# A change to a kernel

A Trainium2 kernel in raw Bass. Each change is traced through the code before it is run; then its result is given, and at the end why.

## The inputs

From the reference program:

~~~python
kernel_name = 'mk_dlrm_tower_d1_rec_r8_e8f1c6'
~~~

The reference program's inputs, by name, type and shape:

~~~text
dense_ctx: float32 [512, 16]
ids: int32 [512, 27]
tbl_0: float32 [1000, 128]
tbl_1: float32 [12500, 128]
tbl_2: float32 [1250, 128]
tbl_3: float32 [1250, 128]
tbl_4: float32 [12500, 128]
tbl_5: float32 [125000, 128]
tbl_6: float32 [1250, 128]
tbl_7: float32 [1250, 128]
tbl_8: float32 [1250, 128]
tbl_9: float32 [1000, 128]
tbl_10: float32 [1000, 128]
tbl_11: float32 [1250, 128]
tbl_12: float32 [1250, 128]
tbl_13: float32 [1000, 128]
tbl_14: float32 [1000, 128]
tbl_15: float32 [12500, 128]
tbl_16: float32 [1250, 128]
tbl_17: float32 [1250, 128]
tbl_18: float32 [1250, 128]
tbl_19: float32 [12500, 128]
tbl_20: float32 [1000, 128]
tbl_21: float32 [12500, 128]
tbl_22: float32 [1000, 128]
tbl_23: float32 [12500, 128]
tbl_24: float32 [1000, 128]
tbl_25: float32 [1000, 128]
tbl_26: float32 [1250, 128]
W_top1: float32 [367, 512]
b_top1: float32 [512]
W_top2: float32 [512, 256]
b_top2: float32 [256]
W_top3: float32 [256, 1]
~~~

## The kernel

This version passes the check below.

~~~python
from contextlib import ExitStack
import concourse.bass as bass
from concourse import mybir
F32 = mybir.dt.float32
F32R = mybir.dt.float32r
F16 = mybir.dt.float16
I32 = mybir.dt.int32
I16 = mybir.dt.int16
ALU = mybir.AluOpType
ACT = mybir.ActivationFunctionType
P = 128
BATCH = 512
DIM = 128
FEATURES = 27
DENSE = 16
HIDDEN1 = 512
HIDDEN2 = 256
TILES = BATCH // P
QUAD = 4
QUADS = P // QUAD
ROWS = [1000, 12500, 1250, 1250, 12500, 125000, 1250, 1250, 1250, 1000, 1000, 1250, 1250, 1000, 1000, 12500,
        1250, 1250, 1250, 12500, 1000, 12500, 1000, 12500, 1000, 1000, 1250]
PICK_ROWS = 1000
GATHER_FEATURES = [f for f in range(FEATURES) if ROWS[f] != PICK_ROWS]
PICK_FEATURES = [f for f in range(FEATURES) if ROWS[f] == PICK_ROWS]
SLOT_FEATURE = PICK_FEATURES + GATHER_FEATURES
GATHERED = len(GATHER_FEATURES)
PICKED = len(PICK_FEATURES)
TURN = 4
TURN_SLOTS = [range(a, min(a + TURN, FEATURES)) for a in range(PICKED, FEATURES, TURN)]
TURNS = len(TURN_SLOTS)
CHUNKS = 8
PICK_PART = PICK_ROWS // CHUNKS
SPRAY = PICK_PART // 16 * 16
IDS_SLOTS = 4
SPLITS = 3
LAST = TILES - 1
WARM_UP = (8, 8)
DVE_BLOCKS = CHUNKS - 1
FIRST_HOT = 2
HOT_SLOTS = 2 * CHUNKS
STEPS = (FEATURES - 1) // 2
WIDE = FEATURES + STEPS
GRAM_QUADS = 8
GRAMS = QUADS // GRAM_QUADS
QUAD_COLUMNS = (QUAD - 1) * 32 + FEATURES
PAIR_N = 9
PAIR_CHUNKS = FEATURES // PAIR_N
PAIR_PART = PAIR_N * STEPS
DENSE_FIRST = P - PAIR_PART
K_ROWS = [P, PAIR_PART + DENSE - DENSE_FIRST, PAIR_PART]
OUT1 = HIDDEN1 // P
OUT2 = HIDDEN2 // P
HALF = OUT1 // 2
def plan():
    order = []
    def ids(*features):
        order.extend(("ids", i, 0) for i in features if i < PICKED)
    def onehot(i):
        order.append(("onehot", i, 0))
    def turn(t, *groups):
        order.extend(("turn", t, g) for g in groups)
    def gram(t, *groups):
        order.extend(("gram", t, j) for j in groups)
    def layer1(t):
        order.extend(("layer1", t, half) for half in range(2))
    def layer2(t):
        order.append(("layer2", t, 0))
    def layer3(t):
        order.append(("layer3", t, 0))
    ids(0, 1, 2)
    early = [(t, g) for t in (0, 1) for g in range(TURNS)][:PICKED - 1]
    for i in range(PICKED):
        onehot(i)
        ids(i + 3)
        if i >= 1:
            turn(early[i - 1][0], early[i - 1][1])
    gram(0, 0, 1, 2, 3)
    turn(1, *range(PICKED - 1 - TURNS, TURNS))
    turn(2, 0, 1)
    gram(1, 0, 1, 2, 3)
    turn(2, 2)
    layer1(0)
    turn(2, 3)
    layer2(0)
    turn(2, 4)
    layer3(0)
    gram(2, 0, 1)
    layer1(1)
    gram(2, 2)
    layer2(1)
    gram(2, 3)
    layer3(1)
    turn(3, 0, 1, 2, 3, 4)
    gram(3, 0, 1, 2, 3)
    order.append(("layer1", 2, 0))
    order.append(("square", LAST, 0))
    order.append(("layer1", 2, 1))
    order.append(("fold", LAST, 0))
    layer2(2)
    layer1(3)
    layer3(2)
    layer2(3)
    layer3(3)
    return order
def build(nc, ids, dense, tables, w1, b1, w2, b2, w3, out):
    order = plan()
    turn_use = {s: n for n, s in enumerate(s for s in order if s[0] in ("ids", "turn", "fold"))}
    acc_use = {s: n for n, s in enumerate(s for s in order if s[0] in ("onehot", "layer1", "layer2", "layer3"))}
    gram_use = {s: n for n, s in enumerate(s for s in order if s[0] == "gram")}
    with ExitStack() as ctx:
        def sb(name, shape, dt=F32):
            return ctx.enter_context(nc.sbuf_tensor(name, shape, dt))
        def ps(name, shape):
            return ctx.enter_context(nc.psum_tensor(name, shape, F32))
        def sem(name):
            return ctx.enter_context(nc.semaphore(name))
        ids_sb = sb("ids_sb", [P, TILES * FEATURES], I32)
        ids_h = sb("ids_h", [P, TILES * FEATURES], F16)
        identity = sb("identity", [P, P])
        identity_h = sb("identity_h", [P, P], F16)
        row_number_i = sb("row_number_i", [P, CHUNKS], I32)
        row_number = sb("row_number", [P, CHUNKS])
        minus_row = sb("minus_row", [P, 1])
        away = sb("away", [PICK_PART, BATCH], F16)
        ids_rows = sb("ids_rows", [P, IDS_SLOTS, BATCH], I16)
        raw = sb("raw", [P, TILES, GATHERED, DIM])
        table = sb("table", [PICK_PART, 2, CHUNKS * DIM])
        table_hi = sb("table_hi", [PICK_PART, SPLITS, CHUNKS * DIM], F32R)
        table_lo = sb("table_lo", [PICK_PART, SPLITS, CHUNKS * DIM], F32R)
        hot = sb("hot", [PICK_PART, HOT_SLOTS, BATCH], F32R)
        vec = sb("vec", [DIM, TILES, P, 32])
        dots = sb("dots", [32, FEATURES, QUAD, QUADS])
        z = sb("z", [P, PAIR_CHUNKS * PAIR_PART])
        pairs = sb("pairs", [P, PAIR_CHUNKS, BATCH])
        w1_sb = sb("w1_sb", [P, PAIR_CHUNKS, HIDDEN1])
        w2_sb = sb("w2_sb", [P, OUT1, HIDDEN2])
        w3_sb = sb("w3_sb", [P, OUT2])
        b1_sb = sb("b1_sb", [P, OUT1])
        b2_sb = sb("b2_sb", [P, OUT2])
        h1 = sb("h1", [P, OUT1, P])
        h2 = sb("h2", [P, OUT2, P])
        y = sb("y", [1, BATCH])
        turn_ps = ps("turn_ps", [P, 2, TURN, P])
        acc_ps = ps("acc_ps", [P, 2, 512])
        gram_ps = ps("gram_ps", [P, 2, GRAM_QUADS, P])
        square_ps = gram_ps[:, :, :, :].rearrange("p b q c -> p (b q c)")[:, 0:WIDE * 32]
        scratch = nc.dram_tensor("scratch", [TILES, FEATURES, WIDE * P], F32, kind="Internal").ap()
        ids_in = sem("ids_in")
        table_in = [sem(f"table_in{r}") for r in range(2)]
        weights_in = sem("weights_in")
        dense_in = sem("dense_in")
        rows_in = [[sem(f"rows_in{t}_{g}") for g in range(TURNS)] for t in range(TILES)]
        dots_out = sem("dots_out")
        pairs_in = [sem(f"pairs_in{t}") for t in range(LAST)]
        y_out = sem("y_out")
        zeroed = sem("zeroed")
        identity_made = sem("identity_made")
        rows_numbered = sem("rows_numbered")
        ids_float = sem("ids_float")
        numbers_float = sem("numbers_float")
        padded = sem("padded")
        hi_made = sem("hi_made")
        lo_made = sem("lo_made")
        away_made = sem("away_made")
        hot_made = sem("hot_made")
        last_hot_made = sem("last_hot_made")
        hot_used = sem("hot_used")
        turned = sem("turned")
        turn_read = sem("turn_read")
        acc_done = sem("acc_done")
        acc_read = sem("acc_read")
        gram_done = sem("gram_done")
        square_done = sem("square_done")
        z_made = sem("z_made")
        gram_read_act = sem("gram_read_act")
        gram_read_dve = sem("gram_read_dve")
        block = ctx.enter_context(nc.Block())
        def gram_read(s, use):
            return gram_ps[32 * s:32 * s + FEATURES, use % 2, :, s * FEATURES:(s + 1) * FEATURES].rearrange("n q m -> n m q")
        def dots_at(s, j):
            return dots[0:FEATURES, :, s, j * GRAM_QUADS:(j + 1) * GRAM_QUADS]
        @block.sync
        def _(sp):
            def load_table(i):
                if i >= 2:
                    sp.wait_ge(lo_made, i - 1)
                src = tables[PICK_FEATURES[i]].rearrange("(p c) d -> p (c d)", c=CHUNKS)
                for a, b in ((0, SPRAY), (SPRAY, PICK_PART)):
                    sp.dma_start(table[a:b, i % 2, :], src[a:b, :]).then_inc(table_in[i % 2], 16)
            sp.dma_start(ids_sb[:, :], ids.rearrange("(p t) f -> p (t f)", t=TILES)).then_inc(ids_in, 16)
            for i in range(4):
                load_table(i)
            row = 0
            for c, k in enumerate(K_ROWS):
                sp.dma_start(w1_sb[0:k, c, :], w1[row:row + k, :]).then_inc(weights_in, 16)
                row += k
            sp.dma_start(w2_sb[:, :, :], w2.rearrange("(c p) n -> p c n", p=P)).then_inc(weights_in, 16)
            sp.dma_start(w3_sb[:, :], w3).then_inc(weights_in, 16)
            sp.dma_start(b1_sb[:, :], b1).then_inc(weights_in, 16)
            sp.dma_start(b2_sb[:, :], b2).then_inc(weights_in, 16)
            sp.dma_start(pairs[PAIR_PART:P, 0, :], dense[0:DENSE_FIRST, :]).then_inc(dense_in, 16)
            sp.dma_start(pairs[PAIR_PART:K_ROWS[1], 1, :], dense[DENSE_FIRST:DENSE, :]).then_inc(dense_in, 16)
            for i in range(4, PICKED):
                load_table(i)
            for t in range(LAST):
                sp.wait_ge(gram_read_act, GRAMS * (t + 1))
                sp.wait_ge(gram_read_dve, GRAMS * (t + 1))
                here = dots[0:FEATURES, :, :, :].rearrange("n m s q -> n (m s q)")
                sp.dma_start(scratch[t, :, 0:FEATURES * P], here).then_inc(dots_out, 16)
                sp.dma_start(scratch[t, :, FEATURES * P:], here[:, 0:STEPS * P]).then_inc(dots_out, 16)
                sp.wait_ge(dots_out, 32 * (t + 1))
                row_len = WIDE * P
                for c in range(PAIR_CHUNKS):
                    first = scratch[t, :, :]
                    n0 = c * PAIR_N
                    src = bass.AP(first.tensor, first.offset + n0 * row_len + (n0 + 1) * P,
                                  [[row_len + P, PAIR_N], [P, STEPS], [1, P]])
                    sp.dma_start(pairs[0:PAIR_PART, c, t * P:(t + 1) * P], src).then_inc(pairs_in[t], 16)
            sp.wait_ge(acc_read, acc_use["layer3", LAST, 0] + 1)
            sp.dma_start(out.rearrange("b o -> o b"), y[:, :]).then_inc(y_out, 16)
            sp.wait_ge(y_out, 16)
        @block.gpsimd
        def _(pool):
            pool.memset(identity[:, :], 0.0).then_inc(zeroed, 1)
            pool.iota(row_number_i[:, :], pattern=[[1, CHUNKS]], base=0, channel_multiplier=CHUNKS)\
                .then_inc(rows_numbered, 1)
            pool.wait_ge(zeroed, 1)
            pool.affine_select(out=identity[:, :], in_=identity[:, :], compare_op=ALU.not_equal, fill=1.0,
                               base=0, pattern=[[-1, P]], channel_multiplier=1).then_inc(identity_made, 1)
            pool.wait_ge(ids_in, 16)
            for t in range(TILES):
                for g, slots in enumerate(TURN_SLOTS):
                    for n in slots:
                        f = SLOT_FEATURE[n]
                        at = t * FEATURES + f
                        pool.indirect_dma_start(raw[:, t, n - PICKED, :], None, tables[f],
                                                bass.IndirectOffsetOnAxis(ap=ids_sb[:, at:at + 1], axis=0))\
                            .then_inc(rows_in[t][g], 16)
        @block.tensor
        def _(pe):
            def warm_up(times):
                for _ in range(times):
                    pe.matmul(acc_ps[:, 1, 0:P], identity[:, :], identity[:, :], start=True, stop=True)
            pe.wait_ge(identity_made, 1)
            warm_up(WARM_UP[0])
            for step in order:
                if step == ("onehot", 0, 0):
                    warm_up(WARM_UP[1])
                kind, t, g = step
                if kind in ("ids", "turn", "fold"):
                    use = turn_use[step]
                    bank = turn_ps[:, use % 2, :, :]
                    if use >= 2:
                        pe.wait_ge(turn_read, use - 1)
                    if kind == "ids":
                        if use == 0:
                            pe.wait_ge(ids_float, 2)
                        for tile in range(TILES):
                            at = tile * FEATURES + PICK_FEATURES[t]
                            last = pe.matmul(bank[:, tile, :], ids_h[:, at:at + 1].broadcast_to([P, P]),
                                             identity_h[:, :], start=True, stop=True)
                    elif kind == "fold":
                        pe.wait_ge(z_made, 1)
                        for c in range(PAIR_CHUNKS):
                            last = pe.transpose(bank[0:PAIR_PART, c, :], z[:, c * PAIR_PART:(c + 1) * PAIR_PART],
                                                identity[:, :])
                    else:
                        slots = TURN_SLOTS[g]
                        pe.wait_ge(rows_in[t][g], 16 * len(slots))
                        for x, n in enumerate(slots):
                            last = pe.transpose(bank[:, x, :], raw[:, t, n - PICKED, :], identity[:, :])
                    last.then_inc(turned, 1)
                    continue
                if kind == "gram":
                    use = gram_use[step]
                    if g == 0:
                        pe.wait_ge(turn_read, turn_use["turn", t, TURNS - 1] + 1)
                        pe.wait_ge(acc_read, acc_use["onehot", PICKED - 1, 0] + 1)
                        if t == 0:
                            pe.wait_ge(padded, 1)
                    if use >= 2:
                        pe.wait_ge(gram_read_act, use - 1)
                        pe.wait_ge(gram_read_dve, use - 1)
                    for x in range(GRAM_QUADS):
                        q = g * GRAM_QUADS + x
                        quad = vec[:, t, q * QUAD:(q + 1) * QUAD, :]
                        last = pe.matmul(gram_ps[0:QUAD_COLUMNS, use % 2, x, 0:QUAD * FEATURES],
                                         quad.rearrange("d s f -> d (s f)")[:, 0:QUAD_COLUMNS], quad[:, :, 0:FEATURES],
                                         start=True, stop=True)
                    last.then_inc(gram_done, 1)
                    continue
                if kind == "square":
                    pe.wait_ge(gram_read_act, GRAMS * TILES)
                    pe.wait_ge(gram_read_dve, GRAMS * TILES)
                    for m in range(1, WIDE):
                        rows = dots[0:FEATURES, m % FEATURES, :, :].rearrange("n s q -> n (s q)")
                        last = pe.transpose(square_ps[:, m * 32:m * 32 + FEATURES], rows,
                                            identity[0:FEATURES, 0:FEATURES])
                    last.then_inc(square_done, 1)
                    continue
                use = acc_use[step]
                bank = acc_ps[:, use % 2, :]
                if use >= 2:
                    pe.wait_ge(acc_read, use - 1)
                if kind == "onehot":
                    i = t
                    pe.wait_ge(hi_made, i + 1)
                    pe.wait_ge(lo_made, i + 1)
                    for c in range(CHUNKS):
                        n = i * CHUNKS + c
                        if c < DVE_BLOCKS:
                            pe.wait_ge(hot_made, i * DVE_BLOCKS + c + 1)
                        else:
                            pe.wait_ge(last_hot_made, i + 1)
                        rows = hot[:, n % HOT_SLOTS, :]
                        pe.matmul(bank, table_hi[:, i % SPLITS, c * DIM:(c + 1) * DIM], rows,
                                  start=(c == 0), stop=False)
                        last = pe.matmul(bank, table_lo[:, i % SPLITS, c * DIM:(c + 1) * DIM], rows,
                                         start=False, stop=(c == CHUNKS - 1))
                        if c < DVE_BLOCKS:
                            last.then_inc(hot_used, 1)
                        else:
                            last.then_inc(acc_done, 1)
                elif kind == "layer1":
                    if t == 0:
                        pe.wait_ge(weights_in, 7 * 16)
                        pe.wait_ge(dense_in, 2 * 16)
                    if t < LAST:
                        pe.wait_ge(pairs_in[t], PAIR_CHUNKS * 16)
                    else:
                        pe.wait_ge(turn_read, turn_use["fold", LAST, 0] + 1)
                    for x in range(HALF):
                        o = g * HALF + x
                        for c, k in enumerate(K_ROWS):
                            last = pe.matmul(bank[:, x * P:(x + 1) * P], w1_sb[0:k, c, o * P:(o + 1) * P],
                                             pairs[0:k, c, t * P:(t + 1) * P],
                                             start=(c == 0), stop=(c == PAIR_CHUNKS - 1))
                    last.then_inc(acc_done, 1)
                elif kind == "layer2":
                    for o in range(OUT2):
                        for c in range(OUT1):
                            if o == 0 and c % HALF == 0:
                                pe.wait_ge(acc_read, acc_use["layer1", t, c // HALF] + 1)
                            last = pe.matmul(bank[:, o * P:(o + 1) * P], w2_sb[:, c, o * P:(o + 1) * P],
                                             h1[:, c, :], start=(c == 0), stop=(c == OUT1 - 1))
                    last.then_inc(acc_done, 1)
                else:
                    pe.wait_ge(acc_read, acc_use["layer2", t, 0] + 1)
                    for c in range(OUT2):
                        last = pe.matmul(bank[0:1, 0:P], w3_sb[:, c:c + 1], h2[:, c, :],
                                         start=(c == 0), stop=(c == OUT2 - 1))
                    last.then_inc(acc_done, 1)
        @block.scalar
        def _(act):
            def split_hi(i):
                act.wait_ge(table_in[i % 2], 32 * (i // 2 + 1))
                if i >= SPLITS:
                    act.wait_ge(acc_done, acc_use["onehot", i - SPLITS, 0] + 1)
                act.copy(table_hi[:, i % SPLITS, :], table[:, i % 2, :]).then_inc(hi_made, 1)
            def last_block(i):
                if i >= 1:
                    act.wait_ge(last_hot_made, i)
                act.activation(away[:, :], ids_rows[0:PICK_PART, i % IDS_SLOTS, :], ACT.Abs,
                               bias=minus_row[0:PICK_PART, :]).then_inc(away_made, 1)
                act.wait_ge(away_made, i + 1)
                if i >= 2:
                    act.wait_ge(acc_done, acc_use["onehot", i - 2, 0] + 1)
                act.activation(hot[:, (i * CHUNKS + CHUNKS - 1) % HOT_SLOTS, :], away[:, :], ACT.Relu,
                               bias=1.0, scale=-1.0).then_inc(last_hot_made, 1)
            act.wait_ge(numbers_float, 2)
            for step in order:
                kind, t, g = step
                if kind == "ids":
                    use = turn_use[step]
                    act.wait_ge(turned, use + 1)
                    if t >= IDS_SLOTS:
                        act.wait_ge(hot_made, DVE_BLOCKS * (t - IDS_SLOTS + 1))
                    act.copy(ids_rows[:, t % IDS_SLOTS, :], turn_ps[:, use % 2, :, :].rearrange("p t b -> p (t b)"))\
                       .then_inc(turn_read, 1)
                    if t < 2:
                        split_hi(t)
                    if t == 2:
                        last_block(0)
                elif kind == "turn":
                    use = turn_use[step]
                    slots = TURN_SLOTS[g]
                    act.wait_ge(turned, use + 1)
                    act.copy(vec[:, t, :, slots.start:slots.stop], turn_ps[:, use % 2, 0:len(slots), :].rearrange("d f p -> d p f"))\
                       .then_inc(turn_read, 1)
                elif kind == "fold":
                    use = turn_use[step]
                    act.wait_ge(turned, use + 1)
                    act.copy(pairs[0:PAIR_PART, :, LAST * P:], turn_ps[0:PAIR_PART, use % 2, 0:PAIR_CHUNKS, :])\
                       .then_inc(turn_read, 1)
                elif kind == "onehot":
                    i = t
                    if i + 2 < PICKED:
                        split_hi(i + 2)
                    if i + 1 < PICKED:
                        last_block(i + 1)
                    use = acc_use[step]
                    act.wait_ge(acc_done, use + 1)
                    act.copy(vec[:, :, :, i], acc_ps[:, use % 2, :].rearrange("d (t p) -> d t p", t=TILES))\
                       .then_inc(acc_read, 1)
                elif kind == "gram":
                    use = gram_use[step]
                    if g == 0 and t >= 1:
                        act.wait_ge(dots_out, 32 * t)
                    act.wait_ge(gram_done, use + 1)
                    for s in (0, 1):
                        last = act.copy(dots_at(s, g), gram_read(s, use))
                    last.then_inc(gram_read_act, 1)
                elif kind == "square":
                    continue
                elif kind == "layer1":
                    use = acc_use[step]
                    if t == 0:
                        act.wait_ge(weights_in, 7 * 16)
                    act.wait_ge(acc_done, use + 1)
                    for x in range(HALF):
                        o = g * HALF + x
                        last = act.activation(h1[:, o, :], acc_ps[:, use % 2, x * P:(x + 1) * P], ACT.Relu,
                                              bias=b1_sb[:, o:o + 1])
                    last.then_inc(acc_read, 1)
                elif kind == "layer2":
                    use = acc_use[step]
                    act.wait_ge(acc_done, use + 1)
                    for o in range(OUT2):
                        last = act.activation(h2[:, o, :], acc_ps[:, use % 2, o * P:(o + 1) * P], ACT.Relu,
                                              bias=b2_sb[:, o:o + 1])
                    last.then_inc(acc_read, 1)
                else:
                    use = acc_use[step]
                    act.wait_ge(acc_done, use + 1)
                    dst = y[:, :].rearrange("o (q s t) -> o s q t", s=QUAD, t=TILES)[:, :, :, t]
                    act.copy(dst, acc_ps[0:1, use % 2, 0:P].rearrange("o (s q) -> o s q", s=QUAD))\
                       .then_inc(acc_read, 1)
        @block.vector
        def _(dve):
            def make_hot(i, first, end):
                dve.wait_ge(turn_read, turn_use["ids", i, 0] + 1)
                for c in range(first, end):
                    if i >= 2:
                        dve.wait_ge(hot_used, (i - 2) * DVE_BLOCKS + c + 1)
                    dve.tensor_scalar(hot[:, (i * CHUNKS + c) % HOT_SLOTS, :], ids_rows[0:PICK_PART, i % IDS_SLOTS, :],
                                      row_number[0:PICK_PART, c:c + 1], None, ALU.is_equal).then_inc(hot_made, 1)
            def split_lo(i):
                dve.wait_ge(table_in[i % 2], 32 * (i // 2 + 1))
                dve.wait_ge(hi_made, i + 1)
                if i >= SPLITS:
                    dve.wait_ge(acc_done, acc_use["onehot", i - SPLITS, 0] + 1)
                dve.tensor_tensor(table_lo[:, i % SPLITS, :], table[:, i % 2, :],
                                  table_hi[:, i % SPLITS, :].bitcast(F32), ALU.subtract).then_inc(lo_made, 1)
            dve.memset(vec[:, :, :, FEATURES:], 0.0).then_inc(padded, 1)
            dve.wait_ge(rows_numbered, 1)
            dve.tensor_copy(row_number[:, :], row_number_i[:, :]).then_inc(numbers_float, 1)
            dve.tensor_scalar(minus_row[:, :], row_number_i[:, CHUNKS - 1:CHUNKS], -1.0, None, ALU.mult)\
               .then_inc(numbers_float, 1)
            dve.wait_ge(ids_in, 16)
            dve.tensor_copy(ids_h[:, :], ids_sb[:, :]).then_inc(ids_float, 1)
            dve.wait_ge(identity_made, 1)
            dve.tensor_copy(identity_h[:, :], identity[:, :]).then_inc(ids_float, 1)
            dve.wait_ge(numbers_float, 1)
            make_hot(0, 0, FIRST_HOT)
            split_lo(0)
            make_hot(0, FIRST_HOT, DVE_BLOCKS)
            for step in order:
                kind, t, g = step
                if kind == "onehot":
                    if t + 1 < PICKED:
                        split_lo(t + 1)
                        make_hot(t + 1, 0, DVE_BLOCKS)
                elif kind == "gram":
                    use = gram_use[step]
                    if g == 0 and t >= 1:
                        dve.wait_ge(dots_out, 32 * t)
                    dve.wait_ge(gram_done, use + 1)
                    for s in (2, 3):
                        last = dve.tensor_copy(dots_at(s, g), gram_read(s, use))
                    last.then_inc(gram_read_dve, 1)
                elif kind == "square":
                    dve.wait_ge(square_done, 1)
                    first = square_ps[:, 32:]
                    src = bass.AP(first.tensor, first.offset, [first.ap[0], [33, FEATURES], [32, STEPS]])
                    dve.tensor_copy(z[:, :].rearrange("p (n k) -> p n k", k=STEPS), src).then_inc(z_made, 1)
def pair_rows():
    dense_row = FEATURES * (FEATURES - 1) // 2
    rows = []
    for c in range(PAIR_CHUNKS):
        for n in range(c * PAIR_N, (c + 1) * PAIR_N):
            for k in range(1, STEPS + 1):
                i, j = sorted((SLOT_FEATURE[n], SLOT_FEATURE[(n + k) % FEATURES]))
                rows.append(j * (j - 1) // 2 + i)
        extra = K_ROWS[c] - PAIR_PART
        rows += range(dense_row, dense_row + extra)
        dense_row += extra
    return rows
def kernel(**inputs):
    import numpy as np
    import concourse.bacc as bacc
    from concourse.bass_utils import run_bass_kernel_spmd
    arrays = {"ids": inputs["ids"]}
    for f in range(FEATURES):
        arrays[f"tbl_{f}"] = inputs[f"tbl_{f}"]
    arrays["dense"] = np.asarray(inputs["dense_ctx"]).reshape(QUADS, QUAD, TILES, DENSE).transpose(3, 2, 1, 0)\
        .reshape(DENSE, BATCH)
    arrays["w1"] = np.asarray(inputs["W_top1"])[np.array(pair_rows())]
    arrays["b1"] = np.asarray(inputs["b_top1"]).reshape(OUT1, P).T
    arrays["w2"] = inputs["W_top2"]
    arrays["b2"] = np.asarray(inputs["b_top2"]).reshape(OUT2, P).T
    arrays["w3"] = np.asarray(inputs["W_top3"]).reshape(OUT2, P).T
    nc = bacc.Bacc("TRN2", target_bir_lowering=False, num_devices=1)
    feeds, aps = {}, {}
    for name, a in arrays.items():
        a = np.ascontiguousarray(a)
        feeds[f"in_{name}"] = a
        aps[name] = nc.dram_tensor(f"in_{name}", a.shape, mybir.dt.from_np(a.dtype), kind="ExternalInput").ap()
    out = nc.dram_tensor("out_y", (BATCH, 1), F32, kind="ExternalOutput").ap()
    build(nc, aps["ids"], aps["dense"], [aps[f"tbl_{f}"] for f in range(FEATURES)], aps["w1"], aps["b1"],
          aps["w2"], aps["b2"], aps["w3"], out)
    result = run_bass_kernel_spmd(nc, [feeds], core_ids=[0])
    return result.results[0]["out_y"]
~~~

## The check

Each version is built for the chip and then run in the instruction-level simulator with its race detector on. The run must end, and the outputs must be finite and agree with the reference within bounds. A version can fail by a data race, a semaphore race, a deadlock, NaN or inf, wrong values, a read of memory that it has not written, or a refusal by the build. The simulator fills memory that was never written with NaN and refuses most reads of bytes that still belong to an earlier tile.

## Change 1, to the kernel above

~~~diff
--- before.py
+++ after.py
@@ -68,11 +68,11 @@
         order.append(("layer2", t, 0))
     def layer3(t):
         order.append(("layer3", t, 0))
-    ids(0, 1, 2)
+    ids(0, 1)
     early = [(t, g) for t in (0, 1) for g in range(TURNS)][:PICKED - 1]
     for i in range(PICKED):
         onehot(i)
-        ids(i + 3)
+        ids(i + 2)
         if i >= 1:
             turn(early[i - 1][0], early[i - 1][1])
     gram(0, 0, 1, 2, 3)
@@ -359,6 +359,7 @@
                     act.wait_ge(acc_done, acc_use["onehot", i - SPLITS, 0] + 1)
                 act.copy(table_hi[:, i % SPLITS, :], table[:, i % 2, :]).then_inc(hi_made, 1)
             def last_block(i):
+                act.wait_ge(turn_read, turn_use["ids", i, 0] + 1)
                 if i >= 1:
                     act.wait_ge(last_hot_made, i)
                 act.activation(away[:, :], ids_rows[0:PICK_PART, i % IDS_SLOTS, :], ACT.Abs,
@@ -380,7 +381,7 @@
                        .then_inc(turn_read, 1)
                     if t < 2:
                         split_hi(t)
-                    if t == 2:
+                    if t == 1:
                         last_block(0)
                 elif kind == "turn":
                     use = turn_use[step]
~~~

### Trace

1. Hunks in order.
 - `plan()`: `ids(0, 1, 2)` becomes `ids(0, 1)` and `ids(i + 3)` becomes `ids(i + 2)`. This moves ids steps, hence `turn_use`, `turn_ps` banks, `turned`, `turn_read` and the timing of `ids_rows`.
 - `last_block`: an added `turn_read` wait on ScalarE before the read of `ids_rows`.
 - The ids branch: `last_block(0)` runs at t == 1 instead of t == 2.

2. Plan coverage. `ROWS` equals 1000 at features 0, 9, 10, 13, 14, 20, 22, 24, 25, so PICKED = 9, GATHERED = 18, TURNS = 5. The loop i = 0..6 emits ids 2..8; i = 7, 8 give 9 and 10, which `if i < PICKED` drops. All nine are present once. `early` has 8 entries, unchanged. New order: ids0, ids1, onehot0, ids2, onehot1, ids3, turn(0,0), onehot2, ids4, turn(0,1). Uses are 0, 1, 2, 3, 4, 5, 6. The total before fold is 9 + 20 = 29, so fold keeps use 29, bank 1.

3. Does each ids copy precede its readers on ScalarE? Onehot step i calls `last_block(i + 1)`, reading slot (i+1) % 4. Step ids(i+1) sits right after onehot(i-1), so it comes first: ids1 before onehot0, ids4 before onehot3, ids8 before onehot7. At i = 8, `i + 1 < PICKED` is false.

4. Queue order alone does not make the copy's data visible. For `last_block(0)` the new wait needs `turn_read` >= 1, raised by ids0's copy. For `last_block(1)` it needs 2, for `last_block(2)` 3, for `last_block(3)` 4. For `last_block(4)`, ids4 has use 5, so 6; the later turn(0,1) can already add the seventh. All increments come from ScalarE copies, and the Trainium skill's PSUM page states that ScalarE's queue is strict FIFO; reaching 6 needs the ids4 copy's own increment. The read is ordered, and no wait names an increment behind it.

5. Can the start-up stall? ScalarE: copy ids0, `split_hi(0)`, copy ids1 (`turned` >= 2, both sent before onehot0), `split_hi(1)`, `last_block(0)`. Then onehot0: `split_hi(2)` waits for `table_in[0]` >= 64, fed by `load_table(2)` after `lo_made` >= 1. VectorE reaches `split_lo(0)` with `turn_read` 1 and `hi_made` 1. PE onehot0 needs `hi_made` 1, `lo_made` 1, `hot_made` 7, `last_hot_made` 1; none waits for ids2. That closes the start.

6. Middle, i = 3. VectorE in onehot step 2 runs `split_lo(3)` (`hi_made` 4, from ScalarE onehot1) and `make_hot(3)`, waiting for `turn_read` 4 (ids3, after ScalarE's onehot1 copy) and `hot_used` from onehot1. ScalarE onehot2 runs `split_hi(4)` (`table_in[0]` 96, after `lo_made` 3; `acc_done` for onehot1) and `last_block(3)` (`acc_done` for onehot1), all before waiting for onehot2. PE onehot3 then has every operand. At the end, `make_hot(8)` in VectorE step 7 needs ids8, copied after onehot6. No cycle appears.

7. Is a slot of `ids_rows` overwritten early? Copy ids4 reuses slot 0 and waits `hot_made` >= 7, closing VectorE's readers; ids8 waits for 35, covering `make_hot(4)`. The ScalarE reader `last_block(t-4)` finished earlier: its `act.wait_ge(away_made, i + 1)` waited for the Abs that reads the slot. The `hot_made` values belong to make_hot calls already ahead on VectorE, so this does not hang.

8. PSUM reuse. PE ids2, use 2, bank 0, waits `turn_read` >= 1, ids0's copy. Ids3, use 3, waits for 2. Turn(0,0), use 4, waits for 3, ids2's copy, which follows ScalarE's onehot0 copy; PE has already finished onehot0 and onehot1 there. ScalarE needs only `acc_done` from those. Two `turn_ps` banks of 2 KiB alternate with those waits intact.

9. `away` and `hot`. `last_block(0)` writes slot 7 first; `last_block(1)` waits `last_hot_made` >= 1 before rewriting `away`; `last_block(2)` waits for onehot0 before slot 7 again. `minus_row` is covered by `numbers_float` >= 2. Warm-up still writes accumulator bank 1 before onehot1 uses it, on the same in-order PE.

10. Later consumers. Gram t = 0 waits for turn(0,4) by `turn_use` and onehot 8 by `acc_read`; both follow the recomputed plan. No operand shape, dtype or allocation changes, so legality and space stand.

11. Weighing: the riskiest access is `last_block(i + 1)` reading a recently copied `ids_rows` slot on the same engine, closed by `act.wait_ge(turn_read, turn_use["ids", i, 0] + 1)`. No fault was found; the forecast is a pass.

Verdict before the run: it passes the check (chance of passing: 95 in 100).

### Result

The version passed the check.

## Why change 1 passed

A near version failed with a data race:

~~~text
RaceCondition: Single-core race (core 0)
READ(ids_rows) without proper synchronization with prior op WRITE(ids_rows) which is Activation instruction #1, but this READ is only synchronized with Activation instructions through #0.
Prior Instruction I-1092 : ACT TensorCopy wait:S[turned]>=1 out=[dt.int16@ids_rows_set:[[2048, 128], [1, 512]]] in=[dt.float32@turn_ps_set:[[1024, 128], [1, 512]]]  update:S[turn_read]++1
Current Instruction I-1099 : ACT Activation out=[dt.float16@away_set:[[512, 125], [1, 512]]] in=[dt.int16@ids_rows_set:[[2048, 125], [1, 512]], dt.float32@minus_row_set:[[1, 125], [1, 1]], 1, 0] func=ActivationFunctionType.Abs  update:S[away_made]++1
~~~

From that version to this one:

~~~diff
--- before.py
+++ after.py
@@ -36,5 +36,5 @@
 SPLITS = 3
 LAST = TILES - 1
-WARM_UP = (6, 4)
+WARM_UP = (8, 8)
 DVE_BLOCKS = CHUNKS - 1
 FIRST_HOT = 2
@@ -360,4 +360,5 @@
                 act.copy(table_hi[:, i % SPLITS, :], table[:, i % 2, :]).then_inc(hi_made, 1)
             def last_block(i):
+                act.wait_ge(turn_read, turn_use["ids", i, 0] + 1)
                 if i >= 1:
                     act.wait_ge(last_hot_made, i)
~~~

The fragile place is `last_block(0)`, now at `if t == 1:`, which reads slot 0 of `ids_rows` written by ScalarE's own ids 0 copy. In the passing kernel it ran at `t == 2`. The third ids step had use 2, so PE first ran `pe.wait_ge(turn_read, use - 1)`, and ScalarE's wait for `turned` >= 3 therefore proved the first copy complete. At `t == 1` ScalarE waits only for `turned` >= 2, and PE skips the `turn_read` wait for use 1, so that chain is gone.

The near version lacks `act.wait_ge(turn_read, turn_use["ids", i, 0] + 1)`. Its message names that pair: I-1092 is the copy with `wait:S[turned]>=1` that writes `ids_rows` and raises `turn_read`. I-1099 is the `Abs` read into `away`, synchronised only through #0. With the added line, `last_block(0)` waits for `turn_read` >= 1.

The rule comes from the message: program order on ScalarE does not count as synchronisation. The VectorE page gives similar trn2 measurements for same-engine read-after-write. There one intervening DVE op removed the stale read. Here other ScalarE work stands between the pair, so whether the near version harms a chip is unclear, not run. The `WARM_UP` values only repeat an identity matmul.

The trace in hindsight. The forecast was right. Step 4 decided it: it says queue order "does not make the copy's data visible" and recounts the added wait as 1, 2, 3, 4 and then 6 for blocks 0 to 4. These values hold, since ids 4 has use 5. The result settles for the checker the stall doubts of steps 5 and 6 and the slot reuse of step 7. The trace did not set out how the old order had protected the read, through PE's `turn_read` wait before the third ids step. No step rested on left-out lines.

To carry over. When a same-engine reader is moved earlier or a step before it is removed, check which semaphore wait had proved the write complete, including chains through another engine, and whether a direct wait on the writer's increment now stands before the read.
